# A change to a kernel

A Trainium2 kernel in raw Bass. Each change is traced through the code before it is run; then its result is given, and at the end why.

## The inputs

From the reference program:

~~~python
kernel_name = 'mk_recurrent_d2_jaxref_r8_d0f701'
~~~

The reference program's inputs, by name, type and shape:

~~~text
L0_attn_q: float32 [2, 1024, 256]
L0_attn_Wq: float32 [256, 2048]
L0_attn_bq: float32 [2048]
L0_attn_Wk: float32 [256, 128]
L0_attn_bk: float32 [128]
L0_attn_Wv: float32 [256, 128]
L0_attn_bv: float32 [128]
L0_attn_Wo: float32 [2048, 256]
L0_attn_bo: float32 [256]
L0_ffn_router_weight: float32 [64, 256]
L0_ffn_e_bias: float32 [64]
L0_ffn_w_gate: float32 [64, 256, 88]
L0_ffn_w_up: float32 [64, 256, 88]
L0_ffn_w_down: float32 [64, 88, 256]
L0_ffn_sh_gate: float32 [256, 88]
L0_ffn_sh_up: float32 [256, 88]
L0_ffn_sh_down: float32 [88, 256]
L1_attn_weight_qkv: float32 [384, 256]
L1_attn_weight_proj: float32 [256, 256]
L1_ffn_w_fc: float32 [1024, 256]
L1_ffn_w_proj: float32 [256, 1024]
~~~

## The kernel

This version passes the check below. Parts that the changes do not touch are left out, as marked.

~~~python
from contextlib import ExitStack
import concourse.bass as bass
from concourse import mybir
F32 = mybir.dt.float32
F16 = mybir.dt.float16
I32 = mybir.dt.int32
ACT = mybir.ActivationFunctionType
ALU = mybir.AluOpType
AX = mybir.AxisListType
P = 128
BATCH, SEQ, D = 2, 1024, 256
NTOK = BATCH * SEQ
NT = NTOK // P
KH = D // P
HQ, DH = 16, 128
NE, FF, TOPK, GROUPS, TOPG = 64, 88, 8, 8, 4
PER_G = NE // GROUPS
CAP = 128
ROUTE_SCALE = 2.5
NH1, NKV1, HD1 = 16, 4, 16
REP1 = NH1 // NKV1
GS1 = (REP1 + 2) * HD1
QKV1 = NKV1 * GS1
FF1 = 4 * D
QB = 128.0
EPS_LN, EPS_Q = 1e-5, 1e-6
SA, SB = 8, 16
GE = 16
NGE = NE // GE
BIG, SENTINEL = 3.0e38, -3.0e38
SKIP = 1.0e6
XR = 7
WG = 2
WR = 3
YS = 4
EARLY = 4
STEPS = 5
SC = 4
NP = NT // 2
GT = 2
RSQRT_SEED = 1597463007.0
WSCALE = 256.0
def build(nc, q, Wk, bk, Wv, bv, Wo, bo, rw, eb, wg, wu, wd, sg, su, sd, wqkv, wpo, wfc, wpj, out):
    x_v = q.rearrange("b (t p) d -> p (b t) d", p=P)
    out_v = out.rearrange("b (t p) d -> p (b t) d", p=P)
    tok_d = nc.dram_tensor("tok_d", (NTOK + P, D + NE), F32, kind="Internal").ap()
    acc_d = [nc.dram_tensor(f"acc_d{i}", (NTOK + P, D), F32, kind="Internal").ap() for i in range(2)]
    slot_d = nc.dram_tensor("slot_d", (NE * CAP,), F32, kind="Internal").ap()
    tok_v = tok_d.rearrange("(t p) d -> p t d", p=P)
    acc_v = [a.rearrange("(t p) d -> p t d", p=P) for a in acc_d]
    with ExitStack() as ctx:
        def sb(name, shape, dt=F32):
            return ctx.enter_context(nc.sbuf_tensor(name, shape, dt))
        def sem(name):
            return ctx.enter_context(nc.semaphore(name))
        two = [ctx.enter_context(nc.psum_tensor(f"two{i}", [P, 1024], F32)) for i in range(4)]
        def bk_(i):
            return two[i // 2][:, (i % 2) * 512:(i % 2) * 512 + 512]
# ... lines 59 to 78 left out
        ident = sb("ident", [P, P])
# ... lines 80 to 109 left out
        A = sb("A", [P, 8192])
# ... lines 111 to 117 left out
        hid = [A[:, 2048 * i:2048 * i + 2048].rearrange("p (q f) -> p q f", q=GT) for i in range(2)]
        F = sb("F", [P, 15104])
        def f_te(i):
            return F[:, 1024 * i:1024 * i + 1024].rearrange("p (t e) -> p t e", t=NT)
# ... lines 122 to 132 left out
        H = F[:, 8192:10752].bitcast(F16)
# ... lines 134 to 144 left out
        at = [0]
        def l1(n):
            at[0] += n
            assert at[0] <= 10752, at
            return F[:, at[0] - n:at[0]]
        hiT = [l1(512).bitcast(F16) for _ in range(2)]
        loT = [l1(512).bitcast(F16) for _ in range(2)]
        hi16 = [l1(512).bitcast(F16) for _ in range(GT)]
        lo16 = [l1(512).bitcast(F16) for _ in range(GT)]
        xq = l1(GT * D).rearrange("p (q d) -> p q d", q=GT)
        qT_hi = l1(GT * D // 2).bitcast(F16).rearrange("p (q k n) -> p q k n", q=GT, k=KH)
        qT_lo = l1(GT * D // 2).bitcast(F16).rearrange("p (q k n) -> p q k n", q=GT, k=KH)
        s1 = l1(GT * D).rearrange("p (q d) -> p q d", q=GT)
        qkv1 = [l1(QKV1).rearrange("p (g c) -> p g c", c=GS1) for _ in range(2)]
        kv0 = [l1(NKV1 * 2 * HD1).rearrange("p (g c) -> p g c", c=2 * HD1) for _ in range(2)]
        pr = l1(D).rearrange("p (g r d) -> p g r d", r=REP1, d=HD1)
# ... lines 161 to 163 left out
        tz = l1(GT * D).rearrange("p (q d) -> p q d", q=GT)
        zu = l1(GT * D).rearrange("p (q d) -> p q d", q=GT)
        sq = [vT[:, FF1 * i:FF1 * i + FF1] for i in range(GT)]
        attT = kT[:, 0:GT * D].rearrange("p (s k n) -> p s k n", s=2, k=KH)
        W = sb("W", [P, 8192])
# ... lines 169 to 179 left out
        ysb = [W[:, 7168 + 256 * r:7424 + 256 * r] for r in range(YS)]
        st1 = sb("st1", [P, GT, 6])
        mv1 = sb("mv1", [P, GT, 2])
        amax, qscale, kvscale, fcscale, hsum, nmean, ssq, hscale, hbias, zhalf, tmpc = [
            sb(n, [P, GT]) for n in ("amax", "qscale", "kvscale", "fcscale", "hsum", "nmean", "ssq", "hscale", "hbias",
                                     "zhalf", "tmpc")]
        gwc = sb("gwc", [P, 2])
        nv, ny, nt2 = [sb(n, [P, 4 * GT]) for n in ("nv", "ny", "nt2")]
        ni = sb("ni", [P, 4 * GT], I32)
# ... lines 189 to 219 left out
        acc_ready, gate_ready, silu_ready, x1_ready, xq_ready, qT_ps, qT_hi_ready, qT_lo_ready = [sem(n) for n in (
            "acc_ready", "gate_ready", "silu_ready", "x1_ready", "xq_ready", "qT_ps", "qT_hi_ready", "qT_lo_ready")]
        scale_ready, qkv_ps, qkv_ready, dif_ready, td_ready, att_ready, attT_ps, attT_ready, s1_ps, s1_ready = [
            sem(n) for n in ("scale_ready", "qkv_ps", "qkv_ready", "dif_ready", "td_ready", "att_ready", "attT_ps",
                             "attT_ready", "s1_ps", "s1_ready")]
        fc_ps, gelu_ready, nmean_ready, sq_ready, hscale_ready, aff_ready, clip_ready, hi_ready, lo_ready, hT1_ps, hT1_ready = [
            sem(n) for n in ("fc_ps", "gelu_ready", "nmean_ready", "sq_ready", "hscale_ready", "aff_ready", "clip_ready",
                             "hi_ready", "lo_ready", "hT1_ps", "hT1_ready")]
        z_ps, ztanh_ready, zu_ready, out_ready, out_stored = [sem(n) for n in (
            "z_ps", "ztanh_ready", "zu_ready", "out_ready", "out_stored")]
        def pair(a, p):
            return a.rearrange("p (s i) d -> p s i d", s=2)[:, :, p, :]
# ... lines 232 to 266 left out
            def load_experts(g):
                r, e = g % WR, g * WG
                for m, src in enumerate((wg, wu)):
                    sp.dma_start(wgu[r][:, :, m, :, :].rearrange("p e k f -> p e (k f)"),
                                 src[e:e + WG].rearrange("e (p k) f -> p e (k f)", k=KH)).then_inc(ld_e[r], 16)
                sp.dma_start(wdn[r], wd[e:e + WG].rearrange("e f n -> f e n")).then_inc(ld_e[r], 16)
# ... lines 273 to 296 left out
        def _(pool):
            step = [0]
            def then(ins):
                step[0] += 1
                ins.then_inc(pool_seq, 1)
                pool.wait_ge(pool_seq, step[0])
# ... lines 303 to 332 left out
            def gather(n):
                if n >= XR:
                    pool.wait_ge(y_ready, n - XR + 1)
                pool.indirect_dma_start(out=xg[n % XR], out_offset=None, in_=tok_d[:, :],
                                        in_offset=bass.IndirectOffsetOnAxis(ap=idxE[:, n:n + 1], axis=0))\
                    .then_inc(xg_ld[n % XR], 16)
# ... lines 339 to 344 left out
            for n in range(NE):
# ... lines 346 to 350 left out
                pool.indirect_dma_start(out=acc_d[n % 2][:, :],
                                        out_offset=bass.IndirectOffsetOnAxis(ap=idxE[:, n:n + 1], axis=0),
                                        in_=ysb[n % YS], in_offset=None, compute_op=ALU.add)\
                    .then_inc(y_added[n % 2], 16)
            def total(p):
                pool.wait_ge(acc_ld[p], 32)
                pool.tensor_tensor(pair(xn, p), pair(xn, p), pair(acc1, p), ALU.add).then_inc(acc_ready, 1)
            def add_gated(p):
                pool.wait_ge(silu_ready, p + 1)
                pool.wait_ge(s0_ready, NT)
                then(pool.tensor_tensor(tg[p % 2], tg[p % 2], pair(s0, p), ALU.mult))
                pool.tensor_tensor(pair(x, p), pair(x, p), tg[p % 2], ALU.add).then_inc(x1_ready, 1)
            def low(n):
                pool.wait_ge(hi_ready, n + 1)
                pool.tensor_tensor(lo16[n % GT], hid[n // GT % 2][:, n % GT, :], hi16[n % GT], ALU.subtract)\
                    .then_inc(lo_ready, 1)
            def finish(n):
                q_, t = n % GT, n // GT + NP * (n % GT)
                pool.wait_ge(zu_ready, n + 1)
                pool.wait_ge(s1_ready, n // GT + 1)
                then(pool.tensor_tensor(zu[:, q_, :], zu[:, q_, :], s1[:, q_, :], ALU.mult))
                pool.tensor_tensor(x[:, t, :], x[:, t, :], zu[:, q_, :], ALU.add).then_inc(out_ready, 1)
            for p in range(3):
                total(p)
            for p in range(2):
                add_gated(p)
            for p in range(NP):
                if p + 3 < NP:
                    total(p + 3)
                for q_ in range(GT):
                    low(GT * p + q_)
                if p + 2 < NP:
                    add_gated(p + 2)
                for q_ in range(GT):
                    finish(GT * p + q_)
        @block.scalar
        def _(sc):
            step = [0]
            def then(ins):
                step[0] += 1
                ins.then_inc(act, 1)
                sc.wait_ge(act, step[0])
            sc.wait_ge(ln1_var, 1)
            sc.activation(rstd[:, :], rstd[:, :], ACT.Sqrt).then_inc(ln1_std, 1)
            sc.wait_ge(rwT_ps, 1)
            sc.activation(rwT[:, :, :], bk_(4)[:, 0:KH * NE].rearrange("p (k e) -> p k e", k=KH), ACT.Copy).then_inc(rwT_ready, 1)
            for t in range(NT):
                sc.wait_ge(xT_ps, t + 1)
                sc.activation(xT[:, t, :, :], bk_(t % 2)[:, 0:D].rearrange("p (k n) -> p k n", k=KH), ACT.Copy)\
                    .then_inc(xT_ready, 1)
            for c in range(2):
                sc.wait_ge(logits_ps, c + 1)
                sc.activation(s_sig[:, 8 * c:8 * c + 8, :], bk_(2 + c).rearrange("p (t e) -> p t e", t=8), ACT.Tanh,
                              scale=0.5).then_inc(tanh_ready, 1)
            sc.wait_ge(ld_w1, 32)
            sc.wait_ge(consts, 1)
# ... lines 407 to 410 left out
            sc.wait_ge(gw_ps, 1)
            sc.activation(gwv[:, :], bk_(7)[:, 0:2], ACT.Copy, scale=1.0 / (FF1 * D)).then_inc(gw_ready, 1)
            sc.wait_ge(bks_ready, 1)
            for c in range(4):
# ... lines 415 to 435 left out
            def shared_gate(c):
                sc.wait_ge(sgu_ps, c + 1)
                if c >= 1:
                    sc.wait_ge(shT_ready, c)
                sc.activation(sh_t, bk_(0)[0:FF, :], ACT.Tanh, scale=0.5).then_inc(stanh_ready, 1)
            def shared_out(c):
                for j in range(2):
                    sc.wait_ge(sdn_ps, 2 * c + j + 1)
                    t = SC * c + 2 * j
                    sc.activation(xn[:, t:t + 2, :], bk_(2 + j).rearrange("p (t d) -> p t d", t=2), ACT.Copy, scale=0.25)\
                        .then_inc(sy_ready, 1)
# ... lines 447 to 453 left out
            def exps(t):
                sc.wait_ge(nmax_ready, t + 1)
                if t >= 2:
                    sc.wait_ge(pT_ps, 2 * (t - 1))
                sc.activation(probs[t % 2], two[2][:, :], ACT.Exp, bias=nmax[:, t:t + 1], scale=1.0,
                              accum_out=rsum[:, t:t + 1]).then_inc(probs_ready, 1)
# ... lines 460 to 477 left out
            def turn(n):
                sc.wait_ge(xgT_ps, n + 1)
                if n >= 2:
                    sc.wait_ge(gu_ps, n - 1)
                sc.activation(xgT[n % 2], bk_(2)[:, 0:D].rearrange("p (k n) -> p k n", k=KH), ACT.Copy)\
                    .then_inc(xgT_ready, 1)
            turn(0)
            for n in range(NE):
# ... lines 486 to 488 left out
                if n >= 2:
                    sc.wait_ge(hT_ready, n - 1)
                sc.activation(eth[n % 2], bk_(6 + n % 2)[0:FF, 0:CAP], ACT.Tanh, scale=0.5).then_inc(gtanh_ready, 1)
                if EARLY + n // STEPS < NT:
                    attention_step(EARLY + n // STEPS, n % STEPS)
            def gate(p):
                sc.wait_ge(acc_ready, p + 1)
                if p >= 2:
                    sc.wait_ge(x1_ready, p - 1)
                sc.activation(tg[p % 2], pair(xn, p), ACT.Tanh, scale=0.5).then_inc(gate_ready, 1)
            def high_q(p):
                sc.wait_ge(qT_ps, p + 1)
                if p:
                    sc.wait_ge(fc_ps, GT * p)
                sc.activation(qT_hi, bk_(0).rearrange("p (q k n) -> p q k n", q=GT, k=KH), ACT.Copy).then_inc(qT_hi_ready, 1)
            def take_qkv(p):
                sc.wait_ge(scale_ready, p + 1)
                sc.wait_ge(qkv_ps, p + 1)
                if p >= 2:
                    sc.wait_ge(att_ready, p - 1)
                sc.activation(qkv1[p % 2], bk_(1)[:, 0:QKV1].rearrange("p (g c) -> p g c", g=NKV1), ACT.Copy,
                              scale=kvscale[:, 1:2]).then_inc(qkv_ready, 1)
                sc.activation(kv0[p % 2], bk_(1)[:, QKV1:512].rearrange("p (g c) -> p g c", g=NKV1), ACT.Copy,
                              scale=kvscale[:, 0:1]).then_inc(qkv_ready, 1)
            def gelu(n):
                q_ = n % GT
                sc.wait_ge(scale_ready, n // GT + 1)
                sc.wait_ge(fc_ps, n + 1)
                if n >= 2 * GT:
                    sc.wait_ge(lo_ready, n - 2 * GT + 1)
                sc.activation(hid[n // GT % 2][:, q_, :], two[1][:, :], ACT.Gelu, scale=fcscale[:, q_:q_ + 1],
                              accum_out=hsum[:, q_:q_ + 1]).then_inc(gelu_ready, 1)
            def square(n):
                q_ = n % GT
                sc.wait_ge(nmean_ready, n // GT + 1)
                sc.activation(sq[q_], hid[n // GT % 2][:, q_, :], ACT.Square, bias=nmean[:, q_:q_ + 1], scale=1.0,
                              accum_out=ssq[:, q_:q_ + 1]).then_inc(sq_ready, 1)
            def centre(n):
                q_ = n % GT
                sc.wait_ge(hscale_ready, n // GT + 1)
                h = hid[n // GT % 2][:, q_, :]
                sc.activation(h, h, ACT.Identity, bias=hbias[:, q_:q_ + 1], scale=hscale[:, q_:q_ + 1])\
                    .then_inc(aff_ready, 1)
            def high(n):
                sc.wait_ge(clip_ready, n + 1)
                if n >= GT:
                    sc.wait_ge(hT1_ps, n - GT + 1)
                sc.activation(hi16[n % GT], hid[n // GT % 2][:, n % GT, :], ACT.Copy).then_inc(hi_ready, 1)
            def take_hT(n):
                sc.wait_ge(hT1_ps, n + 1)
                if n >= 2:
                    sc.wait_ge(z_ps, n - 1)
                sc.activation(hiT[n % 2], bk_(4).bitcast(F16), ACT.Copy).then_inc(hT1_ready, 1)
                sc.activation(loT[n % 2], bk_(5).bitcast(F16), ACT.Copy).then_inc(hT1_ready, 1)
            def half_tanh(p):
                sc.wait_ge(dif_ready, p + 1)
                sc.activation(td[:, :], dif[:, :], ACT.Tanh, scale=0.5 / HD1 ** 0.5).then_inc(td_ready, 1)
            def take_attT(p):
                sc.wait_ge(attT_ps, p + 1)
                sc.activation(attT, bk_(6).rearrange("p (s k n) -> p s k n", s=2, k=KH), ACT.Copy).then_inc(attT_ready, 1)
            def take_s1(p):
                sc.wait_ge(s1_ps, p + 1)
                if p:
                    sc.wait_ge(out_ready, GT * p)
                for q_ in range(GT):
                    ins = sc.activation(s1[:, q_, :], bk_(6)[:, D * q_:D * q_ + D], ACT.Copy, scale=zhalf[:, q_:q_ + 1])
                ins.then_inc(s1_ready, 1)
            def gate2(p):
                sc.wait_ge(z_ps, GT * p + GT)
                for q_ in range(GT):
                    sc.activation(tz[:, q_, :], bk_(7)[:, D * q_:D * q_ + D], ACT.Tanh, scale=zhalf[:, q_:q_ + 1])\
                        .then_inc(ztanh_ready, 1)
            gate(0)
            gate(1)
            high_q(0)
            take_qkv(0)
            for q_ in range(GT):
                gelu(q_)
            for p in range(NP):
                for q_ in range(GT):
                    square(GT * p + q_)
                half_tanh(p)
                if p + 2 < NP:
                    gate(p + 2)
                if p + 1 < NP:
                    high_q(p + 1)
                    take_qkv(p + 1)
                for q_ in range(GT):
                    centre(GT * p + q_)
                take_attT(p)
                for q_ in range(GT):
                    high(GT * p + q_)
                if p + 1 < NP:
                    gelu(GT * p + GT)
                take_hT(GT * p)
                if p + 1 < NP:
                    gelu(GT * p + GT + 1)
                take_hT(GT * p + 1)
                take_s1(p)
                gate2(p)
        @block.vector
        def _(ve):
            step = [0]
            def mark(ins):
                step[0] += 1
                ins.then_inc(dve, 1)
                return step[0]
            def then(ins):
                ve.wait_ge(dve, mark(ins))
            for t in range(NT):
                ve.wait_ge(ld_x[t // 4], 16)
                last = mark(ve.bn_stats(st[:, t, :], x[:, t, :]))
            ve.wait_ge(dve, last)
            for t in range(NT):
                last = mark(ve.bn_aggr(mv[:, t, :], st[:, t, :]))
            ve.wait_ge(dve, last)
            ve.tensor_scalar(rstd[:, :], mv[:, :, 1], EPS_LN, None, ALU.add).then_inc(ln1_var, 1)
            ve.wait_ge(ln1_std, 1)
            then(ve.reciprocal(rstd[:, :], rstd[:, :]))
# ... lines 608 to 610 left out
            ve.wait_ge(ld_w0, 7 * 16)
            ve.tensor_scalar(bks[:, :], bkc[:, :], 1.0 / DH, None, ALU.mult).then_inc(bks_ready, 1)
            ve.wait_ge(gw_ready, 1)
            mark(ve.tensor_scalar(gwc[:, 0:1], gwv[:, 0:1], 1.0 / QB, None, ALU.mult))
# ... lines 615 to 624 left out
            def flat(a):
                return a.rearrange("p t e -> p (t e)")
# ... lines 627 to 686 left out
            def shared_product(c):
                ve.wait_ge(stanh_ready, c + 1)
                then(ve.scalar_tensor_tensor(out=sh_a, in0=sh_t, scalar=1.0, in1=bk_(0)[0:FF, :], op0=ALU.add, op1=ALU.mult))
                if c >= 2:
                    ve.wait_ge(sdn_ps, 2 * (c - 1))
                ve.tensor_tensor(sh_h[c % 2], sh_a, bk_(1)[0:FF, :], ALU.mult).then_inc(shT_ready, 1)
            def top(t):
                ve.wait_ge(sc_ps, t + 1)
                ve.tensor_reduce(nmax[:, t:t + 1], two[2][:, :], AX.X, ALU.max, negate=True).then_inc(nmax_ready, 1)
# ... lines 696 to 736 left out
            def put(n):
                ve.wait_ge(y_ps, n + 1)
                if n >= YS:
                    ve.wait_ge(y_added[n % 2], 16 * (n // 2 - 1))
                ve.tensor_scalar(ysb[n % YS], bk_(3)[:, 0:D], xg[n % XR][:, D + n:D + n + 1], 0.5, ALU.mult, ALU.mult)\
                    .then_inc(y_ready, 1)
# ... lines 743 to 754 left out
            put(NE - 1)
            def rsqrt(cols):
                v, y, t_, i_ = nv[:, cols], ny[:, cols], nt2[:, cols], ni[:, cols]
                then(ve.tensor_scalar(i_, v.bitcast(I32), 1, None, ALU.logical_shift_right))
                then(ve.tensor_scalar(y.bitcast(I32), i_, -1.0, RSQRT_SEED, ALU.mult, ALU.add))
                for _ in range(3):
                    then(ve.tensor_tensor(t_, y, y, ALU.mult))
                    then(ve.scalar_tensor_tensor(out=t_, in0=t_, scalar=-0.5, in1=v, op0=ALU.mult, op1=ALU.mult))
                    then(ve.scalar_tensor_tensor(out=y, in0=t_, scalar=1.5, in1=y, op0=ALU.add, op1=ALU.mult))
            def silu(p):
                ve.wait_ge(gate_ready, p + 1)
                ve.scalar_tensor_tensor(out=tg[p % 2], in0=tg[p % 2], scalar=1.0, in1=pair(xn, p), op0=ALU.add, op1=ALU.mult)\
                    .then_inc(silu_ready, 1)
            def normalise(p):
                ve.wait_ge(x1_ready, p + 1)
                tiles = [(q_, x[:, p + NP * q_, :]) for q_ in range(GT)]
                for q_, row in tiles:
                    last = mark(ve.bn_stats(st1[:, q_, :], row))
                ve.wait_ge(dve, last)
                for q_, row in tiles:
                    last = mark(ve.bn_aggr(mv1[:, q_, :], st1[:, q_, :]))
                ve.wait_ge(dve, last)
                if p:
                    ve.wait_ge(qT_ps, p)
                for q_, row in tiles:
                    last = mark(ve.tensor_scalar(xq[:, q_, :], row, mv1[:, q_, 0:1], None, ALU.subtract))
                ve.wait_ge(dve, last)
                then(ve.tensor_reduce(amax[:, :], xq, AX.X, ALU.max, apply_absolute_value=True))
                then(ve.reciprocal(qscale[:, :], amax[:, :]))
                then(ve.tensor_scalar(qscale[:, :], qscale[:, :], QB, None, ALU.mult))
                for q_ in range(GT):
                    last = mark(ve.tensor_scalar(xq[:, q_, :], xq[:, q_, :], qscale[:, q_:q_ + 1], QB, ALU.mult, ALU.min))
                ve.wait_ge(dve, last)
                ve.tensor_scalar(xq, xq, -QB, None, ALU.max).then_inc(xq_ready, 1)
                var = mv1[:, :, 1]
                mark(ve.tensor_scalar(nv[:, 0:GT], var, EPS_LN, None, ALU.add))
                then(ve.tensor_scalar(nv[:, GT:2 * GT], var, 1.0 + EPS_Q, EPS_Q * EPS_LN, ALU.mult, ALU.add))
            def product_scales(p):
                if p:
                    ve.wait_ge(qkv_ready, 2 * p)
                    ve.wait_ge(gelu_ready, GT * p)
                mark(ve.scalar_tensor_tensor(out=kvscale[:, :], in0=amax[:, :], scalar=1.0 / (QB * WSCALE), in1=ny[:, 0:GT],
                                             op0=ALU.mult, op1=ALU.mult))
                ve.wait_ge(dve, step[0])
                ve.scalar_tensor_tensor(out=fcscale[:, :], in0=amax[:, :], scalar=gwc[:, 0:1], in1=ny[:, GT:2 * GT],
                                        op0=ALU.mult, op1=ALU.mult).then_inc(scale_ready, 1)
            def low_q(p):
                ve.wait_ge(qT_hi_ready, p + 1)
                ve.tensor_tensor(qT_lo, bk_(0).rearrange("p (q k n) -> p q k n", q=GT, k=KH), qT_hi, ALU.subtract)\
                    .then_inc(qT_lo_ready, 1)
            def heads(a):
                return a.unsqueeze(2).to_broadcast([P, NKV1, REP1, HD1])
            def score_difference(p):
                ve.wait_ge(qkv_ready, 2 * p + 2)
                then(ve.tensor_tensor(dk, qkv1[p % 2][:, :, 64:80], kv0[p % 2][:, :, 0:16], ALU.subtract))
                mark(ve.tensor_tensor(dv, qkv1[p % 2][:, :, 80:96], kv0[p % 2][:, :, 16:32], ALU.subtract))
                then(ve.tensor_tensor(pr, qkv1[p % 2][:, :, 0:REP1 * HD1].rearrange("p g (r d) -> p g r d", r=REP1),
                                      heads(dk), ALU.mult))
                ve.tensor_reduce(dif[:, :].rearrange("p (g r) -> p g r", r=REP1), pr, AX.X, ALU.add).then_inc(dif_ready, 1)
            def attend(p):
                att_h = [att[:, s_, :].rearrange("p (g r d) -> p g r d", r=REP1, d=HD1) for s_ in range(2)]
                if p:
                    ve.wait_ge(attT_ps, p)
                mark(ve.tensor_copy(att_h[0], heads(kv0[p % 2][:, :, 16:32])))
                ve.wait_ge(td_ready, p + 1)
                then(ve.tensor_scalar(p1[:, :], td[:, :], 0.5, 0.5, ALU.mult, ALU.add))
                then(ve.tensor_tensor(pr, heads(dv), p1[:, :].rearrange("p (g r) -> p g r", r=REP1).unsqueeze(3)
                                      .to_broadcast([P, NKV1, REP1, HD1]), ALU.mult))
                ve.tensor_tensor(att_h[1], pr, att_h[0], ALU.add).then_inc(att_ready, 1)
            def means(p):
                ve.wait_ge(gelu_ready, GT * p + GT)
                ve.tensor_scalar(nmean[:, :], hsum[:, :], -1.0 / FF1, None, ALU.mult).then_inc(nmean_ready, 1)
            def spreads(p):
                for q_ in range(GT):
                    ve.wait_ge(sq_ready, GT * p + q_ + 1)
                    mark(ve.tensor_reduce(nv[:, 3 * GT + q_:3 * GT + q_ + 1], sq[q_], AX.X, ALU.max))
                then(ve.tensor_scalar(nv[:, 2 * GT:3 * GT], ssq[:, :], 1.0 / FF1, EPS_Q, ALU.mult, ALU.add))
            def hidden_scales(p):
                then(ve.tensor_scalar(hscale[:, :], ny[:, 3 * GT:], QB, None, ALU.mult))
                then(ve.tensor_tensor(hbias[:, :], hscale[:, :], nmean[:, :], ALU.mult))
                then(ve.tensor_tensor(tmpc[:, :], nv[:, 3 * GT:], ny[:, 3 * GT:], ALU.mult))
                if p:
                    ve.wait_ge(ztanh_ready, GT * p)
                    ve.wait_ge(s1_ready, p)
                ve.scalar_tensor_tensor(out=zhalf[:, :], in0=tmpc[:, :], scalar=gwc[:, 1:2], in1=ny[:, 2 * GT:3 * GT],
                                        op0=ALU.mult, op1=ALU.mult).then_inc(hscale_ready, 1)
            def clip(n):
                ve.wait_ge(aff_ready, n + 1)
                h = hid[n // GT % 2][:, n % GT, :]
                ve.tensor_scalar(h, h, QB, -QB, ALU.min, ALU.max).then_inc(clip_ready, 1)
            def silu2(p):
                ve.wait_ge(ztanh_ready, GT * p + GT)
                for q_ in range(GT):
                    if p:
                        ve.wait_ge(out_ready, GT * (p - 1) + q_ + 1)
                    ve.scalar_tensor_tensor(out=zu[:, q_, :], in0=tz[:, q_, :], scalar=1.0, in1=bk_(7)[:, D * q_:D * q_ + D],
                                            op0=ALU.add, op1=ALU.mult).then_inc(zu_ready, 1)
            silu(0)
            silu(1)
            normalise(0)
            rsqrt(slice(0, 2 * GT))
            product_scales(0)
            low_q(0)
            for p in range(NP):
                means(p)
                if p + 1 < NP:
                    normalise(p + 1)
                score_difference(p)
                spreads(p)
                rsqrt(slice(0, 4 * GT))
                hidden_scales(p)
                if p + 1 < NP:
                    product_scales(p + 1)
                    low_q(p + 1)
                attend(p)
                for q_ in range(GT):
                    clip(GT * p + q_)
                if p + 2 < NP:
                    silu(p + 2)
                silu2(p)
        @block.tensor
        def _(pe):
            pe.wait_ge(consts, 1)
# ... lines 878 to 882 left out
            def logits(t):
                pe.wait_ge(xT_ready, t + 1)
                for k in range(KH):
                    ins = pe.matmul(bk_(2 + t // 8)[:, NE * (t % 8):NE * (t % 8) + NE], xT[:, t, k, :], rwT[:, k, :],
                                    start=(k == 0), stop=(k == KH - 1))
                if t % 8 == 7:
                    ins.then_inc(logits_ps, 1)
# ... lines 890 to 902 left out
            pe.wait_ge(gsum_ready, 2)
            pe.matmul(bk_(7)[:, 0:2], ones[:, :], gsum[:, :], start=True, stop=True).then_inc(gw_ps, 1)
            for c in range(4):
                if c:
# ... lines 907 to 945 left out
            def shared_up(c):
                if c:
                    pe.wait_ge(shT_ready, c)
                for m in range(2):
                    for k in range(KH):
                        ins = pe.matmul(bk_(m)[0:FF, :], sgu[:, m, k, :], xT[:, SC * c:SC * c + SC, k, :], start=(k == 0),
                                        stop=(k == KH - 1))
                ins.then_inc(sgu_ps, 1)
            def shared_down(c):
                pe.wait_ge(shT_ready, c + 1)
                for j in range(2):
                    if c:
                        pe.wait_ge(sy_ready, 2 * (c - 1) + j + 1)
                    for i in range(2):
                        at = P * (2 * j + i)
                        ins = pe.matmul(bk_(2 + j)[:, D * i:D * i + D], sh_h[c % 2][:, at:at + P], sdn[:, :], start=True,
                                        stop=True)
                    ins.then_inc(sdn_ps, 1)
# ... lines 964 to 968 left out
            def score(t):
                if t:
                    pe.wait_ge(probs_ready, t)
                for h in range(2):
                    at = (t // 8) * SEQ + 512 * h
                    ins = pe.matmul(two[2][:, 512 * h:512 * h + 512], vT[:, P * t:P * t + P], kT[:, at:at + 512],
                                    start=True, stop=True)
                ins.then_inc(sc_ps, 1)
            def turn_probs(t, h):
                pe.wait_ge(probs_ready, t + 1)
                if h:
                    pe.wait_ge(pT_act, t + 1)
                elif t:
                    pe.wait_ge(pT_dve, t)
                for i in range(4):
                    ins = pe.transpose(bk_(0)[:, P * i:P * i + P], probs[t % 2][:, 512 * h + P * i:512 * h + P * i + P],
                                       ident[:, :])
                ins.then_inc(pT_ps, 1)
# ... lines 987 to 1020 left out
            def turn(n):
                pe.wait_ge(xg_ld[n % XR], 16 * (n // XR + 1))
                if n:
                    pe.wait_ge(xgT_ready, n)
                for k in range(KH):
                    ins = pe.transpose(bk_(2)[:, P * k:P * k + P],
                                       xg[n % XR][:, 0:D].rearrange("p (n k) -> p k n", k=KH)[:, k, :], ident[:, :])
                ins.then_inc(xgT_ps, 1)
            def up(n):
                pe.wait_ge(xgT_ready, n + 1)
                r = (n // WG) % WR
                pe.wait_ge(ld_e[r], 48 * (n // WG // WR + 1))
                if n >= 2:
                    pe.wait_ge(hT_ready, n - 1)
                for m in range(2):
                    for k in range(KH):
                        ins = pe.matmul(bk_(6 + n % 2)[0:FF, CAP * m:CAP * m + CAP], wgu[r][:, n % WG, m, k, :],
                                        xgT[n % 2][:, k, :], start=(k == 0), stop=(k == KH - 1))
                ins.then_inc(gu_ps, 1)
            def down(n):
                pe.wait_ge(hT_ready, n + 1)
                if n:
                    pe.wait_ge(y_ready, n)
                pe.matmul(bk_(3)[:, 0:D], hT[n % 2], wdn[(n // WG) % WR][:, n % WG, :], start=True, stop=True)\
                    .then_inc(y_ps, 1)
# ... lines 1046 to 1057 left out
            def turn_q(p):
                pe.wait_ge(xq_ready, p + 1)
                if p:
                    pe.wait_ge(qT_lo_ready, p)
                for q_ in range(GT):
                    for k in range(KH):
                        ins = pe.transpose(bk_(0)[:, D * q_ + P * k:D * q_ + P * k + P], xq[:, q_, P * k:P * k + P], ident[:, :])
                ins.then_inc(qT_ps, 1)
            def qkv(p):
                pe.wait_ge(qT_lo_ready, p + 1)
                if p:
                    pe.wait_ge(qkv_ready, 2 * p)
                for q_, cols, width in ((1, slice(0, QKV1), GS1), (0, slice(QKV1, 512), 2 * HD1)):
                    i = 0
                    for k in range(KH):
                        for part, w in ((qT_hi, wqT_hi), (qT_lo, wqT_hi), (qT_hi, wqT_lo)):
                            rhs = w[:, k, :].rearrange("p (g c) -> p g c", c=GS1)[:, :, GS1 - width:GS1]
                            ins = pe.matmul(bk_(1)[:, cols], part[:, q_, k, :], rhs, start=(i == 0), stop=(i == 5))
                            i += 1
                ins.then_inc(qkv_ps, 1)
            def fc(n):
                if n:
                    pe.wait_ge(gelu_ready, n)
                for h in range(2):
                    for i, (k, part) in enumerate((k, part) for k in range(KH) for part in (qT_hi, qT_lo)):
                        ins = pe.matmul(bk_(2 + h), part[:, n % GT, k, :], wfcT[:, k, 512 * h:512 * h + 512],
                                        start=(i == 0), stop=(i == 3))
                ins.then_inc(fc_ps, 1)
            def turn_att(p):
                pe.wait_ge(att_ready, p + 1)
                if p:
                    pe.wait_ge(s1_ready, p)
                for s_ in range(2):
                    for k in range(KH):
                        ins = pe.transpose(bk_(6)[:, D * s_ + P * k:D * s_ + P * k + P], att[:, s_, P * k:P * k + P],
                                           ident[:, :])
                ins.then_inc(attT_ps, 1)
            def project(p):
                pe.wait_ge(attT_ready, p + 1)
                for s_ in range(2):
                    for k in range(KH):
                        ins = pe.matmul(bk_(6)[:, D * s_:D * s_ + D], attT[:, s_, k, :], wpoT[:, k, :],
                                        start=(k == 0), stop=(k == KH - 1))
                ins.then_inc(s1_ps, 1)
            def turn_hidden(n):
                pe.wait_ge(lo_ready, n + 1)
                if n:
                    pe.wait_ge(hT1_ready, 2 * n)
                for b, part in ((4, hi16), (5, lo16)):
                    for k in range(FF1 // P):
                        ins = pe.transpose(bk_(b).bitcast(F16)[:, P * k:P * k + P], part[n % GT][:, P * k:P * k + P],
                                           ident16[:, :])
                ins.then_inc(hT1_ps, 1)
            def down1(n):
                pe.wait_ge(hT1_ready, 2 * n + 2)
                if n >= GT:
                    pe.wait_ge(zu_ready, n // GT * GT)
                i = 0
                for k in range(FF1 // P):
                    for part in (hiT, loT):
                        ins = pe.matmul(bk_(7)[:, D * (n % GT):D * (n % GT) + D], part[n % 2][:, P * k:P * k + P],
                                        wpjT[:, k, :], start=(i == 0), stop=(i == 2 * FF1 // P - 1))
                        i += 1
                ins.then_inc(z_ps, 1)
# ... lines 1122 to 1124 left out
            qkv(0)
            for q_ in range(GT):
                fc(q_)
            for p in range(NP):
                if p + 1 < NP:
                    turn_q(p + 1)
                    qkv(p + 1)
                    fc(GT * p + GT)
                turn_att(p)
                turn_hidden(GT * p)
                if p + 1 < NP:
                    fc(GT * p + GT + 1)
                project(p)
                turn_hidden(GT * p + 1)
                for q_ in range(GT):
                    down1(GT * p + q_)
_INS = ["L0_attn_q", "L0_attn_Wk", "L0_attn_bk", "L0_attn_Wv", "L0_attn_bv", "L0_attn_Wo", "L0_attn_bo",
        "L0_ffn_router_weight", "L0_ffn_e_bias", "L0_ffn_w_gate", "L0_ffn_w_up", "L0_ffn_w_down", "L0_ffn_sh_gate",
        "L0_ffn_sh_up", "L0_ffn_sh_down", "L1_attn_weight_qkv", "L1_attn_weight_proj", "L1_ffn_w_fc", "L1_ffn_w_proj"]
def kernel(**inputs):
# ... lines 1145 to 1150 left out
    for name in _INS:
        a = _np.ascontiguousarray(inputs[name])
        arrays[f"in_{name}"] = a
        args.append(nc.dram_tensor(f"in_{name}", a.shape, _mybir.dt.from_np(a.dtype), kind="ExternalInput").ap())
    out = nc.dram_tensor("out_0", (BATCH, SEQ, D), F32, kind="ExternalOutput").ap()
# ... lines 1156 to 1159 left out
~~~

## The check

Each version is built for the chip and then run in the instruction-level simulator with its race detector on. The run must end, and the outputs must be finite and agree with the reference within bounds. A version can fail by a data race, a semaphore race, a deadlock, NaN or inf, wrong values, a read of memory that it has not written, or a refusal by the build. The simulator fills memory that was never written with NaN and refuses most reads of bytes that still belong to an earlier tile.

## Change 1, to the kernel above

~~~diff
--- before.py
+++ after.py
@@ -151,10 +151,10 @@
         loT = [l1(512).bitcast(F16) for _ in range(2)]
         hi16 = [l1(512).bitcast(F16) for _ in range(GT)]
         lo16 = [l1(512).bitcast(F16) for _ in range(GT)]
-        xq = l1(GT * D).rearrange("p (q d) -> p q d", q=GT)
+        xq = [l1(GT * D).rearrange("p (q d) -> p q d", q=GT) for _ in range(2)]
         qT_hi = l1(GT * D // 2).bitcast(F16).rearrange("p (q k n) -> p q k n", q=GT, k=KH)
         qT_lo = l1(GT * D // 2).bitcast(F16).rearrange("p (q k n) -> p q k n", q=GT, k=KH)
-        s1 = l1(GT * D).rearrange("p (q d) -> p q d", q=GT)
+        s1 = [l1(GT * D).rearrange("p (q d) -> p q d", q=GT) for _ in range(2)]
         qkv1 = [l1(QKV1).rearrange("p (g c) -> p g c", c=GS1) for _ in range(2)]
         kv0 = [l1(NKV1 * 2 * HD1).rearrange("p (g c) -> p g c", c=2 * HD1) for _ in range(2)]
         pr = l1(D).rearrange("p (g r d) -> p g r d", r=REP1, d=HD1)
@@ -180,9 +180,9 @@
         ysb = [W[:, 7168 + 256 * r:7424 + 256 * r] for r in range(YS)]
         st1 = sb("st1", [P, GT, 6])
         mv1 = sb("mv1", [P, GT, 2])
-        amax, qscale, kvscale, fcscale, hsum, nmean, ssq, hscale, hbias, zhalf, tmpc = [
-            sb(n, [P, GT]) for n in ("amax", "qscale", "kvscale", "fcscale", "hsum", "nmean", "ssq", "hscale", "hbias",
-                                     "zhalf", "tmpc")]
+        amax, qscale, hsum, nmean, ssq, hscale, hbias, tmpc = [
+            sb(n, [P, GT]) for n in ("amax", "qscale", "hsum", "nmean", "ssq", "hscale", "hbias", "tmpc")]
+        kvscale, fcscale, zhalf = [[sb(f"{n}{i}", [P, GT]) for i in range(2)] for n in ("kvscale", "fcscale", "zhalf")]
         gwc = sb("gwc", [P, 2])
         nv, ny, nt2 = [sb(n, [P, 4 * GT]) for n in ("nv", "ny", "nt2")]
         ni = sb("ni", [P, 4 * GT], I32)
@@ -368,21 +368,23 @@
                 q_, t = n % GT, n // GT + NP * (n % GT)
                 pool.wait_ge(zu_ready, n + 1)
                 pool.wait_ge(s1_ready, n // GT + 1)
-                then(pool.tensor_tensor(zu[:, q_, :], zu[:, q_, :], s1[:, q_, :], ALU.mult))
+                then(pool.tensor_tensor(zu[:, q_, :], zu[:, q_, :], s1[n // GT % 2][:, q_, :], ALU.mult))
                 pool.tensor_tensor(x[:, t, :], x[:, t, :], zu[:, q_, :], ALU.add).then_inc(out_ready, 1)
+            for p in range(4):
+                total(p)
             for p in range(3):
-                total(p)
-            for p in range(2):
                 add_gated(p)
-            for p in range(NP):
+            for p in range(NP + 1):
+                if p + 4 < NP:
+                    total(p + 4)
+                for q_ in range(GT):
+                    if p < NP:
+                        low(GT * p + q_)
+                for q_ in range(GT):
+                    if p:
+                        finish(GT * (p - 1) + q_)
                 if p + 3 < NP:
-                    total(p + 3)
-                for q_ in range(GT):
-                    low(GT * p + q_)
-                if p + 2 < NP:
-                    add_gated(p + 2)
-                for q_ in range(GT):
-                    finish(GT * p + q_)
+                    add_gated(p + 3)
         @block.scalar
         def _(sc):
             step = [0]
@@ -507,16 +509,16 @@
                 if p >= 2:
                     sc.wait_ge(att_ready, p - 1)
                 sc.activation(qkv1[p % 2], bk_(1)[:, 0:QKV1].rearrange("p (g c) -> p g c", g=NKV1), ACT.Copy,
-                              scale=kvscale[:, 1:2]).then_inc(qkv_ready, 1)
+                              scale=kvscale[p % 2][:, 1:2]).then_inc(qkv_ready, 1)
                 sc.activation(kv0[p % 2], bk_(1)[:, QKV1:512].rearrange("p (g c) -> p g c", g=NKV1), ACT.Copy,
-                              scale=kvscale[:, 0:1]).then_inc(qkv_ready, 1)
+                              scale=kvscale[p % 2][:, 0:1]).then_inc(qkv_ready, 1)
             def gelu(n):
                 q_ = n % GT
                 sc.wait_ge(scale_ready, n // GT + 1)
                 sc.wait_ge(fc_ps, n + 1)
                 if n >= 2 * GT:
                     sc.wait_ge(lo_ready, n - 2 * GT + 1)
-                sc.activation(hid[n // GT % 2][:, q_, :], two[1][:, :], ACT.Gelu, scale=fcscale[:, q_:q_ + 1],
+                sc.activation(hid[n // GT % 2][:, q_, :], two[1][:, :], ACT.Gelu, scale=fcscale[n // GT % 2][:, q_:q_ + 1],
                               accum_out=hsum[:, q_:q_ + 1]).then_inc(gelu_ready, 1)
             def square(n):
                 q_ = n % GT
@@ -548,44 +550,52 @@
                 sc.activation(attT, bk_(6).rearrange("p (s k n) -> p s k n", s=2, k=KH), ACT.Copy).then_inc(attT_ready, 1)
             def take_s1(p):
                 sc.wait_ge(s1_ps, p + 1)
-                if p:
-                    sc.wait_ge(out_ready, GT * p)
+                if p >= 2:
+                    sc.wait_ge(out_ready, GT * (p - 1))
+                sc.wait_ge(hscale_ready, p + 1)
                 for q_ in range(GT):
-                    ins = sc.activation(s1[:, q_, :], bk_(6)[:, D * q_:D * q_ + D], ACT.Copy, scale=zhalf[:, q_:q_ + 1])
+                    ins = sc.activation(s1[p % 2][:, q_, :], bk_(6)[:, D * q_:D * q_ + D], ACT.Copy,
+                                        scale=zhalf[p % 2][:, q_:q_ + 1])
                 ins.then_inc(s1_ready, 1)
             def gate2(p):
                 sc.wait_ge(z_ps, GT * p + GT)
                 for q_ in range(GT):
-                    sc.activation(tz[:, q_, :], bk_(7)[:, D * q_:D * q_ + D], ACT.Tanh, scale=zhalf[:, q_:q_ + 1])\
+                    sc.activation(tz[:, q_, :], bk_(7)[:, D * q_:D * q_ + D], ACT.Tanh, scale=zhalf[p % 2][:, q_:q_ + 1])\
                         .then_inc(ztanh_ready, 1)
-            gate(0)
-            gate(1)
+            for p in range(3):
+                gate(p)
             high_q(0)
             take_qkv(0)
             for q_ in range(GT):
                 gelu(q_)
-            for p in range(NP):
-                for q_ in range(GT):
-                    square(GT * p + q_)
-                half_tanh(p)
-                if p + 2 < NP:
-                    gate(p + 2)
+            for p in range(NP + 1):
+                if p < NP:
+                    for q_ in range(GT):
+                        square(GT * p + q_)
                 if p + 1 < NP:
                     high_q(p + 1)
+                if p < NP:
+                    half_tanh(p)
+                if p + 1 < NP:
                     take_qkv(p + 1)
                 for q_ in range(GT):
-                    centre(GT * p + q_)
-                take_attT(p)
-                for q_ in range(GT):
-                    high(GT * p + q_)
-                if p + 1 < NP:
-                    gelu(GT * p + GT)
-                take_hT(GT * p)
-                if p + 1 < NP:
-                    gelu(GT * p + GT + 1)
-                take_hT(GT * p + 1)
-                take_s1(p)
-                gate2(p)
+                    if p + 1 < NP:
+                        gelu(GT * (p + 1) + q_)
+                    if p:
+                        take_hT(GT * (p - 1) + q_)
+                if p < NP:
+                    for q_ in range(GT):
+                        centre(GT * p + q_)
+                    for q_ in range(GT):
+                        high(GT * p + q_)
+                if p:
+                    gate2(p - 1)
+                if p < NP:
+                    take_attT(p)
+                if p + 3 < NP:
+                    gate(p + 3)
+                if p < NP:
+                    take_s1(p)
         @block.vector
         def _(ve):
             step = [0]
@@ -774,29 +784,30 @@
                 for q_, row in tiles:
                     last = mark(ve.bn_aggr(mv1[:, q_, :], st1[:, q_, :]))
                 ve.wait_ge(dve, last)
-                if p:
-                    ve.wait_ge(qT_ps, p)
+                xp = xq[p % 2]
+                if p >= 2:
+                    ve.wait_ge(qT_ps, p - 1)
                 for q_, row in tiles:
-                    last = mark(ve.tensor_scalar(xq[:, q_, :], row, mv1[:, q_, 0:1], None, ALU.subtract))
+                    last = mark(ve.tensor_scalar(xp[:, q_, :], row, mv1[:, q_, 0:1], None, ALU.subtract))
                 ve.wait_ge(dve, last)
-                then(ve.tensor_reduce(amax[:, :], xq, AX.X, ALU.max, apply_absolute_value=True))
+                then(ve.tensor_reduce(amax[:, :], xp, AX.X, ALU.max, apply_absolute_value=True))
                 then(ve.reciprocal(qscale[:, :], amax[:, :]))
                 then(ve.tensor_scalar(qscale[:, :], qscale[:, :], QB, None, ALU.mult))
                 for q_ in range(GT):
-                    last = mark(ve.tensor_scalar(xq[:, q_, :], xq[:, q_, :], qscale[:, q_:q_ + 1], QB, ALU.mult, ALU.min))
+                    last = mark(ve.tensor_scalar(xp[:, q_, :], xp[:, q_, :], qscale[:, q_:q_ + 1], QB, ALU.mult, ALU.min))
                 ve.wait_ge(dve, last)
-                ve.tensor_scalar(xq, xq, -QB, None, ALU.max).then_inc(xq_ready, 1)
+                ve.tensor_scalar(xp, xp, -QB, None, ALU.max).then_inc(xq_ready, 1)
                 var = mv1[:, :, 1]
                 mark(ve.tensor_scalar(nv[:, 0:GT], var, EPS_LN, None, ALU.add))
                 then(ve.tensor_scalar(nv[:, GT:2 * GT], var, 1.0 + EPS_Q, EPS_Q * EPS_LN, ALU.mult, ALU.add))
             def product_scales(p):
-                if p:
-                    ve.wait_ge(qkv_ready, 2 * p)
-                    ve.wait_ge(gelu_ready, GT * p)
-                mark(ve.scalar_tensor_tensor(out=kvscale[:, :], in0=amax[:, :], scalar=1.0 / (QB * WSCALE), in1=ny[:, 0:GT],
-                                             op0=ALU.mult, op1=ALU.mult))
+                if p >= 2:
+                    ve.wait_ge(qkv_ready, 2 * (p - 1))
+                    ve.wait_ge(gelu_ready, GT * (p - 1))
+                mark(ve.scalar_tensor_tensor(out=kvscale[p % 2][:, :], in0=amax[:, :], scalar=1.0 / (QB * WSCALE),
+                                             in1=ny[:, 0:GT], op0=ALU.mult, op1=ALU.mult))
                 ve.wait_ge(dve, step[0])
-                ve.scalar_tensor_tensor(out=fcscale[:, :], in0=amax[:, :], scalar=gwc[:, 0:1], in1=ny[:, GT:2 * GT],
+                ve.scalar_tensor_tensor(out=fcscale[p % 2][:, :], in0=amax[:, :], scalar=gwc[:, 0:1], in1=ny[:, GT:2 * GT],
                                         op0=ALU.mult, op1=ALU.mult).then_inc(scale_ready, 1)
             def low_q(p):
                 ve.wait_ge(qT_hi_ready, p + 1)
@@ -833,10 +844,10 @@
                 then(ve.tensor_scalar(hscale[:, :], ny[:, 3 * GT:], QB, None, ALU.mult))
                 then(ve.tensor_tensor(hbias[:, :], hscale[:, :], nmean[:, :], ALU.mult))
                 then(ve.tensor_tensor(tmpc[:, :], nv[:, 3 * GT:], ny[:, 3 * GT:], ALU.mult))
-                if p:
-                    ve.wait_ge(ztanh_ready, GT * p)
-                    ve.wait_ge(s1_ready, p)
-                ve.scalar_tensor_tensor(out=zhalf[:, :], in0=tmpc[:, :], scalar=gwc[:, 1:2], in1=ny[:, 2 * GT:3 * GT],
+                if p >= 2:
+                    ve.wait_ge(ztanh_ready, GT * (p - 1))
+                    ve.wait_ge(s1_ready, p - 1)
+                ve.scalar_tensor_tensor(out=zhalf[p % 2][:, :], in0=tmpc[:, :], scalar=gwc[:, 1:2], in1=ny[:, 2 * GT:3 * GT],
                                         op0=ALU.mult, op1=ALU.mult).then_inc(hscale_ready, 1)
             def clip(n):
                 ve.wait_ge(aff_ready, n + 1)
@@ -849,29 +860,36 @@
                         ve.wait_ge(out_ready, GT * (p - 1) + q_ + 1)
                     ve.scalar_tensor_tensor(out=zu[:, q_, :], in0=tz[:, q_, :], scalar=1.0, in1=bk_(7)[:, D * q_:D * q_ + D],
                                             op0=ALU.add, op1=ALU.mult).then_inc(zu_ready, 1)
-            silu(0)
-            silu(1)
-            normalise(0)
-            rsqrt(slice(0, 2 * GT))
-            product_scales(0)
-            low_q(0)
-            for p in range(NP):
-                means(p)
+            for p in range(3):
+                silu(p)
+            for p in range(2):
+                normalise(p)
+                rsqrt(slice(0, 2 * GT))
+                product_scales(p)
+                if p == 0:
+                    low_q(0)
+            for p in range(NP + 1):
+                if p < NP:
+                    means(p)
+                    score_difference(p)
                 if p + 1 < NP:
-                    normalise(p + 1)
-                score_difference(p)
-                spreads(p)
-                rsqrt(slice(0, 4 * GT))
-                hidden_scales(p)
-                if p + 1 < NP:
-                    product_scales(p + 1)
                     low_q(p + 1)
-                attend(p)
-                for q_ in range(GT):
-                    clip(GT * p + q_)
                 if p + 2 < NP:
-                    silu(p + 2)
-                silu2(p)
+                    normalise(p + 2)
+                if p < NP:
+                    attend(p)
+                    spreads(p)
+                    rsqrt(slice(0, 4 * GT))
+                    hidden_scales(p)
+                if p + 2 < NP:
+                    product_scales(p + 2)
+                if p < NP:
+                    for q_ in range(GT):
+                        clip(GT * p + q_)
+                if p:
+                    silu2(p - 1)
+                if p + 3 < NP:
+                    silu(p + 3)
         @block.tensor
         def _(pe):
             pe.wait_ge(consts, 1)
@@ -1061,7 +1079,8 @@
                     pe.wait_ge(qT_lo_ready, p)
                 for q_ in range(GT):
                     for k in range(KH):
-                        ins = pe.transpose(bk_(0)[:, D * q_ + P * k:D * q_ + P * k + P], xq[:, q_, P * k:P * k + P], ident[:, :])
+                        ins = pe.transpose(bk_(0)[:, D * q_ + P * k:D * q_ + P * k + P], xq[p % 2][:, q_, P * k:P * k + P],
+                                           ident[:, :])
                 ins.then_inc(qT_ps, 1)
             def qkv(p):
                 pe.wait_ge(qT_lo_ready, p + 1)
@@ -1125,19 +1144,21 @@
             qkv(0)
             for q_ in range(GT):
                 fc(q_)
-            for p in range(NP):
+            for p in range(NP + 1):
                 if p + 1 < NP:
                     turn_q(p + 1)
                     qkv(p + 1)
-                    fc(GT * p + GT)
-                turn_att(p)
-                turn_hidden(GT * p)
-                if p + 1 < NP:
-                    fc(GT * p + GT + 1)
-                project(p)
-                turn_hidden(GT * p + 1)
                 for q_ in range(GT):
-                    down1(GT * p + q_)
+                    if p + 1 < NP:
+                        fc(GT * (p + 1) + q_)
+                    if p:
+                        turn_hidden(GT * (p - 1) + q_)
+                if p:
+                    for q_ in range(GT):
+                        down1(GT * (p - 1) + q_)
+                if p < NP:
+                    turn_att(p)
+                    project(p)
 _INS = ["L0_attn_q", "L0_attn_Wk", "L0_attn_bk", "L0_attn_Wv", "L0_attn_bv", "L0_attn_Wo", "L0_attn_bo",
         "L0_ffn_router_weight", "L0_ffn_e_bias", "L0_ffn_w_gate", "L0_ffn_w_up", "L0_ffn_w_down", "L0_ffn_sh_gate",
         "L0_ffn_sh_up", "L0_ffn_sh_down", "L1_attn_weight_qkv", "L1_attn_weight_proj", "L1_ffn_w_fc", "L1_ffn_w_proj"]
~~~

### Trace

1. Hunks in order.
   - `xq` and `s1` become two 512-word slots each in F. `kvscale`, `fcscale` and `zhalf` become pairs of small tensors.
   - Pool: `finish` reads `s1[n // GT % 2]`. `total` leads by 4 and `add_gated` by 3; `finish` lags one pair, with a trip p=8.
   - ScalarE: scales by parity, `take_s1` waits changed, loop rotated so `take_hT` and `gate2` lag a pair.
   - VectorE: `xp` by parity, waits relaxed to p-2, `normalise` and `product_scales` lead by 2, `silu` by 3, `silu2` lags.
   - TensorE: `turn_q` reads `xq[p % 2]`; `turn_hidden` and `down1` lag (banks 4, 5, 7); `turn_att` and `project` (bank 6) close each trip.

2. Space under `assert at[0] <= 10752`. hiT, loT, hi16 and lo16 take 4096 words; xq 1024 (5120); qT_hi and qT_lo 512 (5632); s1 1024 (6656); qkv1 768 (7424); kv0 256 (7680); pr 256 (7936); tz and zu 1024 (8960). Lines 161 to 163 are left out. `att` needs 512 words, dk and dv 64 each: 9600. If two 512-word `tg` slots sit there as well, the sum is 10624, still 128 words under. The full sum rests on unseen lines, but the visible shapes fit.

3. Does the growth past 8192 hit `H`? The old assert already allowed addresses to 10752. The visible layer-1 writers start behind `acc_ready`, after `total` waited `acc_ld[p]` for the accumulated expert output. The loads themselves are left out. No visible overlap with a live tenant follows.

4. Prologue. ScalarE `gate(2)` waits `x1_ready` 1, from `add_gated(0)`, which needs `silu_ready` 1 from `silu(0)` after `gate(0)`. Pool does totals 0..3 first, and those need nothing from ScalarE. `silu(2)` then meets `gate_ready` 3. For `tg[0]`, `add_gated(0)` finishes before `gate(2)`, so reuse is ordered.

5. `normalise(1)` now precedes the loop. Can it spoil `amax` for pair 0? `product_scales(0)` reads amax before it in VectorE's strict FIFO, and then `low_q(0)` blocks on `qT_hi_ready`. Several completed `mark` ops, waited with `ve.wait_ge(dve, last)`, separate the last reader from the new amax write. `product_scales(1)` uses the new amax and the ny made by the second `rsqrt(slice(0, 2 * GT))`. In trip p, `normalise(p+2)` fills `nv[0:2GT]`, `spreads` fills the rest, the full rsqrt runs, and `product_scales(p+2)` consumes it. At p=6 and 7 the first columns are merely recomputed from old finite values.

6. xq reuse. `normalise(P)` overwrites the slot of P-2 after `ve.wait_ge(qT_ps, p - 1)`: for P=2 the value 1 means `turn_q(0)` is done; for P=7 the value 6 means `turn_q(5)`. Exactly the needed count.

7. Scale reuse. `product_scales(P)` waits `qkv_ready` 2(P-1) and `gelu_ready` 2(P-1). P=2 gives 2 and 2, pair 0 consumed. P=7 gives 12 and 12, pairs 0..5 consumed. `hidden_scales(P)` overwrites zhalf of P-2 after `ztanh_ready` 2(P-1) and `s1_ready` P-1; P=2 gives 2 and 1, so `gate2(0)` and `take_s1(0)` are complete. Closed.

8. `s1` slots: `take_s1(2)` waits `out_ready` 2, both finishes of pair 0; `take_s1(7)` waits 12, through pair 5. It also gained `hscale_ready` p+1. Later `gate2(p)` stands behind that wait on ScalarE, so its zhalf is written. `finish` waits `s1_ready` pair+1 and selects the same parity.

9. Does the earlier `gelu(p+1)` overwrite `hsum` before `means(p)` reads it? On ScalarE `square(p)` precedes it and waits `nmean_ready` p+1, which is that read's completion. For ssq and sq, `square(p+1)` follows `take_s1(p)`, which waited `hscale_ready` p+1, after `spreads(p)`. The hid half is protected by `lo_ready` n-3; n=4 asks 1, low(0), and n=5 asks 2. hscale and hbias: `clip(p)` waited every `centre(p)` before the next `hidden_scales`.

10. hi16, lo16, hiT, loT. `high(2)` waits `hT1_ps` 1, `high(3)` 2. `low(n)` inherits that through `hi_ready`. `take_hT(2)` waits `z_ps` 1, so `down1(0)` has released slot 0; n=3 waits 2. With both hidden turns before both down products, `turn_hidden(1)` needs `hT1_ready` 2 from `take_hT(0)`, and its z wait starts only at n=2. No cycle. Banks 4 and 5 are read before being rewritten.

11. Banks 6 and 7, tz, zu. `turn_att(p)` waits `s1_ready` p, `project(p)` waits `attT_ready`. `down1(2)` waits `zu_ready` 2, which covers both of pair 0's reads of bank 7 and of tz. `gate2(1)` waits `z_ps` 4, behind that. `silu2` waits both tanhs, so ScalarE and VectorE never read bank 7 together. It also waits `out_ready` before rewriting zu. The PSUM bank-collision rule of the Trainium skill (PSUM) is kept.

12. Query path. In trip p, `high_q(p+1)` waits `fc_ps` 2(p+1); those products ran a trip earlier. `low_q(p+1)` follows `qT_hi_ready`. `turn_q(p+1)` waits `qT_lo_ready` p+1 before bank 0 is rewritten. `take_qkv(p+1)` waits `att_ready` p, so qkv1 and kv0 of that parity are free. `attend(p)` reuses pr only after `td_ready`, which follows `dif_ready`.

13. Deadlock walk, trip 0. VectorE: means, score difference, then `low_q(1)`. ScalarE: square(0), `high_q(1)` needing `turn_q(1)`, whose xq came in the prologue. `normalise(2)` needs `x1_ready` 3 from the Pool prologue. `half_tanh(0)` feeds attend; spreads and scales then free centre, clip and high. PE runs qkv(1), fc(2), fc(3), `turn_att(0)`, project(0). ScalarE `take_attT(0)`, `gate(3)` (`acc_ready` 4 already, `x1_ready` 2), `take_s1(0)`. `silu(3)` then frees `add_gated(3)`.

14. Middle trip 3: `normalise(5)` needs `x1_ready` 6, from `add_gated(5)` in Pool trip 2, behind `finish(2)` and `finish(3)` (pair 1). Those need `silu2(1)`, which VectorE issued in trip 2 before `silu(5)`. `hidden_scales(3)` needs `ztanh_ready` 4 from `gate2(1)` in ScalarE trip 2. All point backwards.

15. Last trip 8: TensorE turns hidden 14, 15 and runs down1; ScalarE does `take_hT` 14, 15 and `gate2(7)`; VectorE `silu2(7)`; Pool finishes 14, 15. Every pair is produced once, in the old count order, so the store's view of `out_ready` keeps its meaning.

16. Weighing: the riskiest new access is the early `gelu(p+1)` write of hsum, closed by `sc.wait_ge(nmean_ready, n // GT + 1)` in `square`. Residual risk lies in the unseen F layout and tiny added tensors. The forecast is a pass.

Verdict before the run: it passes the check (chance of passing: 88 in 100).

### Result

The version passed the check.

## Why change 1 passed

A near version deadlocked:

~~~text
DeadlockException: Deadlock detected!
simulate(): machine quiescent with 36 timeline(s) still parked — deadlock:
  core 0 I-1779: parked on SemWait { wait: SyncWait { sync_type: semaphore, id: 212, ant_name: Some("clip_ready"), wait_mode: sem_ge_imm, wait_value: Some(1), wait_reg: None }, receive_overhead_ns: 8 }
  core 0 I-248: parked on SemWait { wait: SyncWait { sync_type: semaphore, id: 220, ant_name: Some("out_ready"), wait_mode: sem_ge_imm, wait_value: Some(1), wait_reg: None }, receive_overhead_ns: 0 }
[cut]
~~~

From that version to this one:

~~~diff
--- before.py
+++ after.py
@@ -378,6 +378,4 @@
                 if p + 4 < NP:
                     total(p + 4)
-                if p + 3 < NP:
-                    add_gated(p + 3)
                 for q_ in range(GT):
                     if p < NP:
@@ -386,4 +384,6 @@
                     if p:
                         finish(GT * (p - 1) + q_)
+                if p + 3 < NP:
+                    add_gated(p + 3)
         @block.scalar
         def _(sc):
@@ -884,6 +884,4 @@
                 if p + 2 < NP:
                     product_scales(p + 2)
-                if p + 3 < NP:
-                    silu(p + 3)
                 if p < NP:
                     for q_ in range(GT):
@@ -891,4 +889,6 @@
                 if p:
                     silu2(p - 1)
+                if p + 3 < NP:
+                    silu(p + 3)
         @block.tensor
         def _(pe):
~~~

The easiest place to break was the order of each loop trip. ScalarE now issues `gate(p + 3)` only after `high(GT * p + q_)`, and `high` stops at `sc.wait_ge(clip_ready, n + 1)`. VectorE must therefore issue `clip` before `silu(p + 3)`, because `silu` stops at `ve.wait_ge(gate_ready, p + 1)`.

The near version placed `silu(p + 3)` before the clips. In trip 0 `silu(3)` needs `gate_ready` 4, but the prologue gives only 3. The fourth comes from `gate(3)`, behind `high(0)`, which needs `clip_ready` 1 from `clip(0)`, queued behind `silu(3)`. The message shows exactly that wait on `clip_ready` with value 1. The wait on `out_ready` with value 1 is likely the output store, a victim of the same cycle. The matching VectorE wait, on `gate_ready`, is not among the printed lines; by the code it would be in the cut part.

In this version `clip(0)` and `clip(1)` precede `silu(3)`, so `high(0)` and `high(1)` run and ScalarE reaches `gate(3)`, whose `acc_ready` 4 and `x1_ready` 2 come from Pool's prologue. In trips 1 to 4 `silu2(p - 1)` also precedes `silu(p + 3)`, and its `gate2(p - 1)` precedes `gate(p + 3)`, so the two queues agree.

The deciding rule comes from the code: a wait blocks everything later on its own queue, so two queues must not each hold back what the other awaits.

On a chip. No chip run of this version is shown, and a pass in the simulator leaves that open.

The trace in hindsight. The forecast was right. Step 13 decided it: it walked trip 0 with clip and high before `gate(3)` and put `silu(3)` last, though it did not single out that placement as what prevents a cycle. Step 14 extended the walk to a middle trip. 

Step 2 rested partly on left-out lines for att, dk, dv and tg; the pass settles that the build's `assert at[0] <= 10752` holds. Step 3's doubt about `H` rested on unseen loads; the simulator run raised nothing there. Step 16 named the early `hsum` write as the riskiest access. Its closing line is sound, since `square` waits for `means` before the next `gelu` on ScalarE, but the near run shows the tighter spot was the queue order.

To carry over. When a software-pipelined loop is rotated across engines, list for each pair of engines the order of their mutual waits in trip 0 and in a middle trip. Check that a stage run ahead, such as `silu(p + 3)`, does not stand before the increment its own producer's queue still needs.
